# A change to a kernel

A Trainium2 kernel in raw Bass. Each change is traced through the code before it is run; then its result is given, and at the end why.

## The inputs

From the reference program:

~~~python
kernel_name = 'mk_adj_resnorm_d4_adj_r2_8dc669'
~~~

The reference program's inputs, by name, type and shape:

~~~text
x: float32 [32, 256, 256]
adj: float32 [32, 256, 256]
nodemask: bool [32, 256]
L0_gnn_W: float32 [256, 512]
L1_gnn_W1: float32 [256, 256]
L1_gnn_b1: float32 [256]
L1_gnn_W2: float32 [256, 256]
L1_gnn_b2: float32 [256]
L1_gnn_W3: float32 [256, 256]
L1_gnn_b3: float32 [256]
L2_gnn_W_qkv: float32 [256, 1536]
L2_gnn_W_out: float32 [512, 256]
L2_gnn_b_out: float32 [256]
L3_gnn_W_qk: float32 [128, 256]
L3_gnn_W_v: float32 [256, 256]
~~~

## The kernel

This version passes the check below. Parts that the changes do not touch are left out, as marked.

~~~python
from contextlib import ExitStack
import numpy as np
import concourse.bass as bass
from concourse import mybir
F32 = mybir.dt.float32
F32R = mybir.dt.float32r
ALU = mybir.AluOpType
ACT = mybir.ActivationFunctionType
AX = mybir.AxisListType
def graph_blocks_kernel(nc, x_d, adj_d, nodemask, xT_d, adjT_d, w0_d, w123_d, L1_b1, L1_b2, L1_b3, wqkv_d, wout_d,
                        L2_bout, w3_d, out):
    G, N, F = out.shape
    P = 128
    NT = N // P
# ... lines 15 to 23 left out
    BIG = 2.0 ** 100
    L3C = 2 * D + F
    HALF = 16
    assert (N, F, PAIRS, G % 2) == (256, 256, 4, 0)
    out_d = out.rearrange("g (n p) f -> g p n f", p=P)
    ctx = ExitStack()
    with ctx:
        def sb(name, shape, dt=F32):
            return ctx.enter_context(nc.sbuf_tensor(name, shape, dt))
        def sem(name):
            return ctx.enter_context(nc.semaphore(name))
        def sems(name, n=2):
            return [sem(f"{name}_{i}") for i in range(n)]
        w123_raw = sb("w123_raw", [P, 3, FT, F])
        work = sb("work", [P, 2, 2 * NT * 2 * N])
# ... lines 39 to 44 left out
        one = sb("one", [1, 1])
# ... lines 46 to 52 left out
        mask_all_u8 = sb("mask_all_u8", [G, N], nodemask.dtype)
        mask_all = sb("mask_all", [G, N])
        mask_col = sb("mask_col", [P, NT, G])
        big_col = sb("big_col", [P, NT, G])
        mask_row = sb("mask_row", [P, 2, N], nodemask.dtype)
        x_sb = sb("x_sb", [P, 2, NT, F])
        adj_sb = sb("adj_sb", [P, 2, NT, N])
        xT_sb = sb("xT_sb", [P, 2, FT, N])
        adjT_sb = sb("adjT_sb", [P, 2, NT, N])
        exp_adj = sb("exp_adj", [P, NT, N])
        adj_junk = sb("adj_junk", [P, NT, N])
        deg = sb("deg", [P, NT])
        rdeg = sb("rdeg", [P, NT])
        extra = sb("extra", [P, 2, NT, N])
        minus_big = sb("minus_big", [P, 2, NT, N])
        sb("space_0", [P, HALF])
        adjT = [sb(f"adjT_{s}", [P, ADJS, NT, N], F32R) for s in "hl"]
        sb("space_1", [P, HALF])
        fT = [sb(f"fT_{s}", [P, FT, N], F32R) for s in "hl"]
# ... lines 72 to 76 left out
        hid = sb("hid", [P, FT, N])
        hidT = [sb(f"hidT_{s}", [P, FT, N], F32R) for s in "hl"]
# ... lines 79 to 81 left out
        x2T = [sb(f"x2T_{s}", [P, FT, N], F32R) for s in "hl"]
        v_sb = sb("v_sb", [P, NT, INNER])
        w0_raw = v_sb
        qkT = [sb(f"qkT_{s}", [P, 2, 2, N + HALF], F32R)[:, :, :, 0:N] for s in "hl"]
# ... lines 86 to 89 left out
        probT = work[:, 1].rearrange("p (a h j i) -> p a h j i", a=2, h=2, j=NT)
        sb("space_2", [P, HALF // 2])
        oT = [sb(f"oT_{s}", [P, PAIRS, N], F32R) for s in "hl"]
        x3_pre = sb("x3_pre", [P, NT, F])
        x3 = sb("x3", [P, NT, F])
        x3T = [sb(f"x3T_{s}", [P, FT, N], F32R) for s in "hl"]
        qkv3 = sb("qkv3", [P, NT, L3C])
        w3_raw = qkv3
        k3 = sb("k3", [P, NT, 2, D], F32R)
        gate_junk = sb("gate_junk", [P, NT, 2, D])
        minus_gate = sb("minus_gate", [P, NT])
# ... lines 101 to 108 stand in the diff
        wout_raw = y_sb.rearrange("p b t f -> p (b t) f")
        early_sup, early_hidT = ([o[:, 2 * i:2 * i + 2] for o in oT] for i in range(2))
        def fT_of(g):
            return x3T if g == 1 else fT
        def sup_of(g):
            return early_sup if g == 1 else sup
        def hid_of(g):
            return x3_pre if g == 1 else hid
        def hidT_of(g):
            return early_hidT if g == 1 else hidT
        bn = sb("bn", [P, 4, NT, 6])
# ... lines 120 to 133 left out
        ADJK = 4
        GATE_ROW = 5
        GATE_COL = 5
        SUP = (5, 4, 1)
        HID = (1, 5)
        QK = (3, 6, 1, 0)
        SCORES = (2, 6, 4, 0)
        PROBT = ((6, 1), (7, 6), (2, 3), (5, 0))
        PV = (6, 7, 1, 0)
        MASK = 0
        def bank(n):
# ... lines 145 to 150 stand in the diff
        (dma_mask, dma_w3, dma_wqkv, dma_wout, dma_biases) = (
# ... lines 152 to 157 stand in the diff
        act_x3, act_y = sem("act_x3"), sem("act_y")
        (pe_mask, pe_w0, pe_w3, pe_xT, pe_adjT, pe_sup0, pe_self, pe_agg, pe_gcn, pe_x2T, pe_v,
         pe_qk, pe_scores, pe_probT, pe_pv, pe_y, pe_x3T, pe_proj3, pe_adjk, pe_gate_row, pe_gate_col) = (
            sem(n) for n in ("pe_mask", "pe_w0", "pe_w3", "pe_xT", "pe_adjT", "pe_sup0", "pe_self", "pe_agg",
                             "pe_gcn", "pe_x2T", "pe_v", "pe_qk", "pe_scores", "pe_probT", "pe_pv",
                             "pe_y", "pe_x3T", "pe_proj3", "pe_adjk", "pe_gate_row", "pe_gate_col"))
        pe_sup, pe_hid = sems("pe_sup", 3), sems("pe_hid")
        (act_w, act_mask, act_mask_fp, act_xT, act_adjT, act_deg, act_exp_adj, act_minus_big, act_sup0, act_self,
         act_x1_hi, act_x2T, act_v, act_qk, act_exp, act_probT, act_oT, act_x3T, act_qkv3, act_gate_exp,
         act_gate_col) = (
            sem(n) for n in ("act_w", "act_mask", "act_mask_fp", "act_xT", "act_adjT", "act_deg", "act_exp_adj",
                             "act_minus_big", "act_sup0", "act_self", "act_x1_hi", "act_x2T", "act_v", "act_qk",
                             "act_exp", "act_probT", "act_oT", "act_x3T", "act_qkv3", "act_gate_exp",
                             "act_gate_col"))
        act_sup, act_hid, act_hid_hi = sems("act_sup", 3), sems("act_hid"), sems("act_hid_hi")
        (dve_w, dve_xT, dve_adjT, dve_deg, dve_rdeg, dve_adj_sum, dve_extra, dve_sup0, dve_agg, dve_x1_pre,
         dve_x1_b3, dve_x1_lo, dve_x2_pre, dve_x2_bout, dve_x2T, dve_qk, dve_scores, dve_rsum, dve_prob, dve_oT,
         dve_x3_pre, dve_x3T, dve_k3_hi, dve_k3, dve_gate,
         dve_gate_shift, dve_gate_rsum, dve_gate_prob, dve_x4_pre, dve_y) = (
            sem(n) for n in ("dve_w", "dve_xT", "dve_adjT", "dve_deg", "dve_rdeg", "dve_adj_sum", "dve_extra",
                             "dve_sup0", "dve_agg", "dve_x1_pre", "dve_x1_b3", "dve_x1_lo", "dve_x2_pre",
                             "dve_x2_bout", "dve_x2T", "dve_qk", "dve_scores", "dve_rsum", "dve_prob", "dve_oT",
                             "dve_x3_pre", "dve_x3T", "dve_k3_hi", "dve_k3", "dve_gate", "dve_gate_shift",
                             "dve_gate_rsum", "dve_gate_prob", "dve_x4_pre", "dve_y"))
        dve_sup, dve_hid, dve_x = sems("dve_sup", 3), sems("dve_hid"), sems("dve_x", 3)
        dve_bn, dve_mv = sems("dve_bn", 4), sems("dve_mv", 4)
        def once(g):
            return min(g + 1, G)
# ... lines 186 to 189 left out
        def live(g):
            return 0 <= g < G
        def loaded(g):
            return 16 * (g // 2 + 1)
        def x3_done(eng, g):
            if g < ACT_X3:
                reuse(eng, act_x3, once(g))
            else:
                eng.wait_ge(dve_x[2], g - ACT_X3 + 1)
        def y_done(eng, g):
            if g < ACT_Y:
                reuse(eng, act_y, once(g))
            else:
                eng.wait_ge(dve_y, g - ACT_Y + 1)
        def reuse(eng, semaphore, n):
            if n > 0:
                eng.wait_ge(semaphore, n)
# ... lines 207 to 212 stand in the diff
        def _(sp):
            def fetch(dst, src, g, semaphore):
                sp.dma_start(dst[:, g % 2], src[bass.ds(g, 1)].rearrange("g p n f -> (g p) n f")) \
                    .then_inc(semaphore[g % 2], 16)
            def load_x(g):
                fetch(xT_sb, xT_d, g, dma_xT)
            def load_adjT(g):
                fetch(adjT_sb, adjT_d, g, dma_adjT)
            def load_adj(g):
                fetch(adj_sb, adj_d, g, dma_adj)
            def load_nodes(g):
                fetch(x_sb, x_d, g, dma_x)
                sp.dma_start(mask_row[:, g % 2], nodemask[bass.ds(g, 1)].broadcast_to([P, N])) \
                    .then_inc(dma_mask_row[g % 2], 16)
            def load_rest(g):
                load_adjT(g)
                load_adj(g)
                load_nodes(g)
            def load(g):
                reuse(sp, dve_x1_pre, once(g - 2))
                reuse(sp, dve_adjT, once(g - 2))
                reuse(sp, dve_xT, once(g - 2))
                reuse(sp, dve_adj_sum, once(g - 2))
                reuse(sp, act_deg, once(g - 2))
                reuse(sp, dve_extra, once(g - 2))
# ... lines 238 to 243 stand in the diff
                sp.dma_start(out_d[bass.ds(g, 1)].rearrange("g p n f -> (g p) n f"), y_sb[:, b]) \
                    .then_inc(dma_out[b], 16)
            sp.dma_start(mask_all_u8[:, :], nodemask).then_inc(dma_mask, 16)
            load_x(0)
            def load_w0(half):
                sp.dma_start(w0_raw[:, :, (1 - half) * F:(2 - half) * F], w0_d[half]).then_inc(dma_w0[half], 16)
            def load_w123(i):
                sp.dma_start(w123_raw[:, i], w123_d[i]).then_inc(dma_w123[i], 16)
            load_w0(0)
            load_w0(1)
# ... lines 254 to 261 left out
            sp.dma_start(b1_col[:, :], L1_b1.rearrange("(k p) -> p k", p=P), allow_slow_non_contiguous=True) \
                .then_inc(dma_biases, 16)
            sp.dma_start(b2_col[:, :], L1_b2.rearrange("(k p) -> p k", p=P), allow_slow_non_contiguous=True) \
                .then_inc(dma_biases, 16)
            sp.dma_start(b3_row[:, :], L1_b3.rearrange("(a f) -> a f", a=1).broadcast_to([P, F])) \
                .then_inc(dma_biases, 16)
            sp.dma_start(bout_row[:, :], L2_bout.rearrange("(a f) -> a f", a=1).broadcast_to([P, F])) \
                .then_inc(dma_biases, 16)
            load_adj(1)
            load_nodes(1)
            sp.dma_start(wqkv_raw[:, :, :], wqkv_d).then_inc(dma_wqkv, 16)
# ... lines 273 to 280 stand in the diff
                sp.wait_ge(dma_out[b], 16 * (G // 2))
        @block.gpsimd
        def _(pool):
            nc.gpsimd.memset(one[:, :], 1.0)
            nc.gpsimd.memset(eps[:, :], LN_EPS)
            nc.gpsimd.memset(minus_half[:, :], -0.5).then_inc(pool_const, 1)
            nc.gpsimd.memset(ident[:, :], 0.0).then_inc(pool_ident, 1)
            pool.wait_ge(pool_ident, 1)
            nc.gpsimd.affine_select(out=ident[:, :], in_=ident[:, :], compare_op=ALU.not_equal, fill=1.0,
                                    base=0, pattern=[[-1, P]], channel_multiplier=1).then_inc(pool_ident, 1)
            pool.wait_ge(pool_const, 1)
            def norm_rstd(k, g):
# ... lines 293 to 300 left out
                if k >= 2 and g < (ACT_X3, ACT_Y)[k - 2]:
                    nc.gpsimd.tensor_scalar(minus_mean[:, k - 2], mv[:, k, :, 0], -1.0, None, ALU.mult) \
# ... lines 303 to 305 left out
                    nc.gpsimd.tensor_tensor(centre[:, k - 2], minus_mean[:, k - 2], rstd[:, k], ALU.mult) \
# ... lines 307 to 338 left out
        def _(act):
# ... lines 340 to 377 left out
            def degrees(g):
# ... lines 379 to 381 left out
                reuse(act, dve_rdeg, once(g - 1))
# ... lines 383 to 386 left out
            def adj_exp(g):
# ... lines 388 to 390 left out
                reuse(act, dve_extra, once(g - 1))
                nc.scalar.activation(exp_adj[:, :, :], adj_sb[:, g % 2], ACT.Exp, scale=-1.0) \
                    .then_inc(act_exp_adj, 1)
            def mask_bias(g):
# ... lines 395 to 399 left out
                for t in range(NT):
                    last = nc.scalar.activation(minus_big[:, g % 2, t], mask_row[:, g % 2], ACT.Copy,
                                                bias=-BIG, scale=big_col[:, t, g:g + 1])
                last.then_inc(act_minus_big, 1)
            def sup0_hi(g):
# ... lines 405 to 410 left out
                else:
                    reuse(act, pe_gcn, once(g - 1))
                    act.wait_ge(pe_sup0, once(g))
                copy(sup_of(g)[0][:, :, :], halves(bank(SUP0))).then_inc(act_sup0, 1)
            def self_copy(g):
# ... lines 416 to 418 left out
                reuse(act, dve_agg, once(g - 1))
# ... lines 420 to 430 left out
            def hidden(layer, g):
# ... lines 432 to 436 left out
                for h in range(FT):
                    last = nc.scalar.activation(hid_of(g)[:, h], bank(HID[layer])[:, h * N:(h + 1) * N], ACT.Relu,
                                                bias=(b1_col, b2_col)[layer][:, h:h + 1])
# ... lines 440 to 462 left out
            def exps(g, p, i):
# ... lines 464 to 466 left out
                for h in range(2):
                    last = nc.scalar.activation(prob[:, p % 2, i, h], prob[:, p % 2, i, h], ACT.Exp,
                                                bias=shift[:, p % 2, h, i:i + 1], scale=-1.0,
# ... lines 470 to 476 left out
            def out_hi(g, p):
# ... lines 478 to 480 left out
                copy(oT[0][:, p], bank(PV[p])[:, 0:N]).then_inc(act_oT, 1)
            def x3_hi(g):
                if not live(g):
                    return
                act.wait_ge(pe_x3T, once(g))
                copy(x3T[0][:, :, :], halves(bank(X3T))).then_inc(act_x3T, 1)
            def tail_qkv(g):
                if not live(g):
                    return
                act.wait_ge(pe_proj3, once(g))
                copy(qkv3[:, :, :], bank2(PROJ3)[:, :, 0:L3C]).then_inc(act_qkv3, 1)
            def gate_exps(g):
# ... lines 493 to 504 stand in the diff
                    return
                act.wait_ge(pool_centre[k - 2], once(g))
                if k == 2:
                    reuse(act, dve_x4_pre, once(g - 1))
                if k == 3:
                    reuse(act, dma_out[g % 2], 16 * (g // 2))
                src, dst = ((x3_pre, x3), (x4_pre, y_sb[:, g % 2]))[k - 2]
                for t in range(NT):
                    last = nc.scalar.activation(dst[:, t], src[:, t], ACT.Identity,
                                                bias=centre[:, k - 2, t:t + 1], scale=rstd[:, k, t:t + 1])
                last.then_inc(act_y if k == 3 else act_x3, 1)
            def slot(s):
                probs_t(s - 3, 2, 0)
                probs_t(s - 3, 2, 1)
                hidden(0, s - 1)
                hidden_hi(0, s - 1)
                probs_t(s - 3, 3, 0)
                probs_t(s - 3, 3, 1)
                out_hi(s - 3, 2)
                x_hi(s)
# ... lines 525 to 534 stand in the diff
                adj_exp(s)
                exps(s - 2, 1, 1)
                mask_bias(s - 1)
                adj_hi(s)
                norm_apply(3, s - 5)
                sup_hi(2, s - 1)
                sup0_hi(s)
# ... lines 542 to 548 stand in the diff
                probs_t(s - 2, 1, 1)
                x2_hi(s - 1)
                norm_apply(2, s - 3)
                exps(s - 2, 2, 0)
                exps(s - 2, 2, 1)
                out_hi(s - 2, 0)
                x3_hi(s - 3)
                x1_hi(s)
                exps(s - 2, 3, 0)
                qk_hi(s - 1, 0)
                exps(s - 2, 3, 1)
# ... lines 560 to 563 left out
            def first_graphs():
# ... lines 565 to 676 left out
                tail_qkv(0)
                sup_hi(0, 3)
                qk_hi(2, 1)
                probs_t(1, 2, 0)
                probs_t(1, 2, 1)
                probs_t(1, 3, 0)
                hidden(0, 3)
                probs_t(1, 3, 1)
                x_hi(4)
                hidden_hi(0, 3)
                out_hi(1, 2)
                out_hi(1, 3)
                adj_hi(4)
                gate_exps(0)
                sup_hi(1, 3)
                exps(2, 0, 0)
                exps(2, 0, 1)
                exps(2, 1, 0)
                exps(2, 1, 1)
                qk_hi(2, 2)
                hidden(1, 3)
                hidden_hi(1, 3)
                self_copy(4)
                adj_exp(4)
                sup_hi(2, 3)
                mask_bias(3)
# ... lines 703 to 709 stand in the diff
                probs_t(2, 1, 0)
                probs_t(2, 1, 1)
                norm_apply(2, 1)
                exps(2, 2, 0)
                exps(2, 2, 1)
                x3_hi(1)
                x1_hi(4)
                out_hi(2, 0)
                out_hi(2, 1)
                exps(2, 3, 0)
# ... lines 720 to 724 left out
            def last_graphs():
                probs_t(G - 2, 2, 0)
                probs_t(G - 2, 2, 1)
                probs_t(G - 2, 3, 0)
                probs_t(G - 2, 3, 1)
                qk_hi(G - 1, 2)
                norm_apply(3, G - 4)
                exps(G - 1, 0, 0)
                out_hi(G - 2, 2)
                exps(G - 1, 0, 1)
                out_hi(G - 2, 3)
                exps(G - 1, 1, 0)
                exps(G - 1, 1, 1)
# ... lines 738 to 744 stand in the diff
                exps(G - 1, 2, 0)
                exps(G - 1, 2, 1)
                x3_hi(G - 2)
                exps(G - 1, 3, 0)
                values(G - 1)
                exps(G - 1, 3, 1)
                tail_qkv(G - 2)
                out_hi(G - 1, 0)
                out_hi(G - 1, 1)
                probs_t(G - 1, 2, 0)
# ... lines 755 to 759 left out
                gate_exps(G - 2)
                gate_column(G - 2)
                x3_hi(G - 1)
                tail_qkv(G - 1)
                gate_exps(G - 1)
                gate_column(G - 1)
# ... lines 766 to 771 left out
        def _(dve):
            V_ = nc.vector
            def f32(ap):
                return ap.bitcast(F32)
            def lo(dst, src, hi_part):
                return V_.tensor_tensor(dst, src, f32(hi_part), ALU.subtract)
# ... lines 778 to 796 left out
            def norm_sums(k, src):
                for t in range(NT):
                    last = V_.bn_stats(out=bn[:, k, t], in_=src[:, t])
                last.then_inc(dve_bn[k], 1)
            def norm_stats(k, g):
# ... lines 802 to 805 left out
                if k == 1:
                    dve.wait_ge(dve_x2_pre, once(g))
                if k == 2:
                    dve.wait_ge(dve_x3_pre, once(g))
                if k == 3:
                    dve.wait_ge(dve_x4_pre, once(g))
                norm_sums(k, (x1_pre, x2_pre, x3_pre, x4_pre)[k])
            def norm_mean(k, g):
# ... lines 814 to 816 left out
                for t in range(NT):
                    last = V_.bn_aggr(out=mv[:, k, t], in_=bn[:, k, t])
                last.then_inc(dve_mv[k], 1)
            def norm_apply(k, g):
# ... lines 821 to 824 left out
                if k == 2:
                    dve.wait_ge(dve_x4_pre, once(g - 1))
                if k == 3:
                    dve.wait_ge(dma_out[g % 2], 16 * (g // 2))
                for t in range(NT):
                    last = V_.tensor_scalar(dst[:, t], src[:, t], mv[:, k, t, 0:1], rstd[:, k, t:t + 1],
                                            ALU.subtract, ALU.mult)
# ... lines 832 to 842 left out
            def degrees(g):
# ... lines 844 to 846 left out
                V_.tensor_scalar(rdeg[:, :], deg[:, :], DEG_EPS, None, ALU.max).then_inc(dve_deg, 1)
                dve.wait_ge(dve_deg, once(g))
                V_.reciprocal(rdeg[:, :], rdeg[:, :]).then_inc(dve_rdeg, 1)
            def adj_sum(g):
# ... lines 851 to 853 left out
                V_.tensor_tensor(exp_adj[:, :, :], exp_adj[:, :, :], adj_sb[:, g % 2], ALU.add) \
                    .then_inc(dve_adj_sum, 1)
            def adj_extra(g):
# ... lines 857 to 861 left out
                reuse(dve, dve_prob, nth2(g - 2, 3, 1))
                dve.wait_ge(dve_adj_sum, once(g))
                for t in range(NT):
                    last = V_.scalar_tensor_tensor(out=extra[:, g % 2, t], in0=mask_row[:, g % 2],
                                                   scalar=mask_col[:, t, g:g + 1], in1=exp_adj[:, t],
                                                   op0=ALU.mult, op1=ALU.mult)
# ... lines 868 to 873 left out
            def aggregate(g):
# ... lines 875 to 879 left out
                for t in range(NT):
                    last = V_.scalar_tensor_tensor(out=x1_pre[:, t], in0=bank(AGG)[:, t * F:(t + 1) * F],
                                                   scalar=rdeg[:, t:t + 1], in1=self_part[:, t],
                                                   op0=ALU.mult, op1=ALU.add)
                last.then_inc(dve_agg, 1)
            def relu_residual(g):
# ... lines 886 to 889 left out
                V_.scalar_tensor_tensor(out=x1_pre[:, :, :], in0=x1_pre[:, :, :], scalar=0.0, in1=x_sb[:, g % 2],
                                        op0=ALU.max, op1=ALU.add).then_inc(dve_x1_pre, 1)
            def bias_sum(dst, src, row):
                return V_.tensor_tensor(dst, src, row[:, :].unsqueeze(1).broadcast_to([P, NT, F]), ALU.add)
# ... lines 894 to 918 left out
            def gcn_out(g):
# ... lines 920 to 922 left out
                V_.tensor_tensor(x2_pre[:, :, :], halves(bank(GCN)), x1_b3[:, :, :], ALU.add) \
                    .then_inc(dve_x2_pre, 1)
# ... lines 925 to 934 left out
            def scores(g, p, i):
# ... lines 936 to 939 left out
                for h in range(2):
                    last = V_.tensor_tensor_reduce(
                        out=prob[:, p % 2, i, h], in0=bank(SCORES[p] + h)[:, i * N:(i + 1) * N],
# ... lines 943 to 945 left out
            def recip_sums(g, p):
# ... lines 947 to 950 left out
                V_.reciprocal(rsum[:, p % 2], psum_exp[:, p % 2]).then_inc(dve_rsum, 1)
            def probs(g, p, h):
# ... lines 953 to 956 left out
                for i in range(NT):
                    last = V_.scalar_tensor_tensor(out=prob[:, p % 2, i, h], in0=prob[:, p % 2, i, h],
                                                   scalar=rsum[:, p % 2, h, i:i + 1], in1=extra[:, g % 2, i],
                                                   op0=ALU.mult, op1=ALU.add)
                last.then_inc(dve_prob, 1)
            def out_lo(g, p):
# ... lines 963 to 965 left out
                lo(oT[1][:, p], bank(PV[p])[:, 0:N], oT[0][:, p]).then_inc(dve_oT, 1)
            def attention_out(g):
# ... lines 968 to 972 left out
                V_.tensor_tensor(x3_pre[:, :, :], halves(bank(Y)), x2_bout[:, g % 2], ALU.add) \
# ... lines 974 to 979 left out
            def tail_k(g):
# ... lines 981 to 983 left out
                V_.tensor_copy(k3[:, :, 0], qkv3[:, :, D:2 * D]).then_inc(dve_k3_hi, 1)
                dve.wait_ge(dve_k3_hi, once(g))
                lo(k3[:, :, 1], qkv3[:, :, D:2 * D], k3[:, :, 0]).then_inc(dve_k3, 1)
            def tail_gate(g):
                if not live(g):
                    return
                dve.wait_ge(pe_adjk, once(g))
                for t in range(NT):
                    last = V_.tensor_tensor_reduce(
                        out=gate_junk[:, t], in0=bank(ADJK)[:, t * P:(t + 1) * P].rearrange("p (a d) -> p a d", a=2),
                        in1=qkv3[:, t, 0:D].unsqueeze(1).broadcast_to([P, 2, D]), scale=-QK_SCALE, scalar=0.0,
                        op0=ALU.mult, op1=ALU.add, accum_out=minus_gate[:, t:t + 1])
                last.then_inc(dve_gate, 1)
# ... lines 997 to 1016 stand in the diff
                    last = V_.scalar_tensor_tensor(out=x4_pre[:, t], in0=qkv3[:, t, 2 * D:L3C],
                                                   scalar=gate_col[:, t:t + 1], in1=x3[:, t],
                                                   op0=ALU.mult, op1=ALU.add)
                last.then_inc(dve_x4_pre, 1)
            def slot(s):
                scores(s - 4, 0, 0)
# ... lines 1023 to 1035 stand in the diff
                probs(s - 4, 0, 0)
# ... lines 1037 to 1042 stand in the diff
                attention_out(s - 5)
                adj_lo(s - 2)
                sup_lo(2, s - 3)
                norm_stats(2, s - 5)
                probs(s - 4, 1, 1)
                gcn_out(s - 3)
                sup0_lo(s - 2)
                norm_mean(2, s - 5)
                norm_stats(1, s - 3)
                norm_mean(1, s - 3)
                aggregate(s - 2)
# ... lines 1054 to 1176 left out
                qk_lo(1, 0)
                probs(0, 3, 0)
                probs(0, 3, 1)
                adj_sum(2)
                qk_lo(1, 1)
                out_lo(0, 1)
                adj_extra(2)
            def last_graphs():
                scores(G - 3, 0, 0)
                hidden_lo(0, G - 2)
                out_lo(G - 4, 2)
                scores(G - 3, 0, 1)
                scores(G - 3, 1, 0)
                gate_maximum(G - 5)
                out_lo(G - 4, 3)
                scores(G - 3, 1, 1)
                x_lo(G - 1)
                sup_lo(1, G - 2)
                recip_sums(G - 3, 0)
                x1_bias(G - 2)
                probs(G - 3, 0, 0)
                hidden_lo(1, G - 2)
                degrees(G - 1)
                qk_lo(G - 3, 2)
                recip_sums(G - 3, 1)
                gate_probs(G - 5)
                probs(G - 3, 0, 1)
                probs(G - 3, 1, 0)
                probs(G - 3, 1, 1)
                adj_lo(G - 1)
# ... lines 1207 to 1239 left out
                probs(G - 3, 2, 1)
                probs(G - 3, 3, 0)
                probs(G - 3, 3, 1)
                norm_mean(3, G - 5)
                out_lo(G - 3, 1)
                qk_lo(G - 2, 1)
                x1_bias(G - 1)
                tail_gate(G - 4)
                hidden_lo(0, G - 1)
                scores(G - 2, 0, 0)
                scores(G - 2, 0, 1)
                scores(G - 2, 1, 0)
                scores(G - 2, 1, 1)
                gate_maximum(G - 4)
                gate_probs(G - 4)
                out_lo(G - 3, 2)
                sup_lo(1, G - 1)
                recip_sums(G - 2, 0)
                adj_extra(G - 1)
                out_lo(G - 3, 3)
                probs(G - 2, 0, 0)
                probs(G - 2, 0, 1)
                qk_lo(G - 2, 2)
                hidden_lo(1, G - 1)
                recip_sums(G - 2, 1)
                attention_out(G - 3)
                norm_stats(2, G - 3)
                sup_lo(2, G - 1)
                probs(G - 2, 1, 0)
                norm_mean(2, G - 3)
                gcn_out(G - 1)
                probs(G - 2, 1, 1)
                norm_stats(1, G - 1)
                norm_mean(1, G - 1)
                qk_lo(G - 2, 3)
# ... lines 1275 to 1303 left out
                gate_maximum(G - 3)
# ... lines 1305 to 1309 left out
                gate_probs(G - 3)
# ... lines 1311 to 1336 left out
                gate_maximum(G - 2)
                x2_bias(G - 1)
                norm_apply(3, G - 3)
                gate_probs(G - 2)
# ... lines 1341 to 1350 left out
                gate_maximum(G - 1)
                gate_probs(G - 1)
# ... lines 1353 to 1362 left out
        def _(pe):
# ... lines 1364 to 1376 left out
            def block_of(i, size=P):
                return slice(i * size, (i + 1) * size)
            def transpose_tiles(dst, src):
                for r in range(2):
                    for t in range(2):
                        last = nc.tensor.transpose(dst[:, r * N + t * P:r * N + (t + 1) * P],
                                                   src[:, t, block_of(r)], ident[:, :])
# ... lines 1384 to 1387 left out
            def nodes_product(dst, left, right, part, late=LEFT_LATE):
                for t in range(NT):
                    last = product(dst[:, t * F:(t + 1) * F],
                                   [(cut(left, A, k, block_of(t)), cut(right, A, k)) for k in range(FT)],
# ... lines 1392 to 1396 left out
            def mask_columns():
                pe.wait_ge(act_mask_fp, 1)
                for t in range(NT):
                    last = nc.tensor.transpose(bank(MASK)[:, t * G:(t + 1) * G], mask_all[:, block_of(t)],
                                               ident[0:G, 0:G])
                last.then_inc(pe_mask, 1)
            def support0(g, part):
                if not live(g):
                    return
                if part == HI:
                    weights(g, W0)
                    reuse(pe, act_oT, nth(g - 3, 3))
                    pe.wait_ge(act_xT, once(g))
                    reuse(pe, dve_oT, nth(g - 3, 3))
# ... lines 1411 to 1415 left out
            def self_product(g):
# ... lines 1417 to 1420 left out
                reuse(pe, act_self, once(g - 1))
# ... lines 1422 to 1424 left out
            def aggregate(g, part):
                if not live(g):
                    return
                if part == HI:
# ... lines 1429 to 1431 left out
                    reuse(pe, dve_scores, nth2(g - 2, 0, 1))
# ... lines 1433 to 1437 left out
            def mix(g, part):
                if not live(g):
                    return
                if part == HI:
                    pe.wait_ge(act_x1_hi, once(g))
                    reuse(pe, dve_x2_pre, once(g - 1))
                else:
                    pe.wait_ge(dve_x1_lo, once(g))
                last = nodes_product(bank(SUP[0]), fT_of(g), [a[:, g % ADJS] for a in adjT], part)
                if part == LO:
                    last.then_inc(pe_sup[0], 1)
            def support(layer, g, part):
                if not live(g):
                    return
                if part == HI:
                    weights(g, W1 + layer)
# ... lines 1454 to 1459 stand in the diff
                else:
                    if layer == 1:
                        pe.wait_ge(dve_hid[0], once(g))
                    if layer == 2:
                        pe.wait_ge(dve_hid[1], once(g))
                last = nodes_product(bank(SUP[layer]), hidT_of(g), [w[:, layer] for w in w123], part)
                if part == LO:
                    last.then_inc(pe_sup[layer], 1)
            def hidden(layer, g, part):
                if not live(g):
                    return
                if part == HI:
                    pe.wait_ge(act_sup[layer], once(g))
                    if layer == 0:
                        weights(g, W1)
                        reuse(pe, act_qkv3, once(g - 3))
# ... lines 1476 to 1498 left out
            def values(g, part):
# ... lines 1500 to 1511 left out
                for t in range(NT):
                    last = product(bank(VALUES + t), [(cut(x2T, A, k, block_of(t)), cut(wqkv, A, k, 2)) for k in range(FT)],
# ... lines 1514 to 1516 left out
            def qk(g, p):
# ... lines 1518 to 1520 left out
                if (p, g) == (2, 31):
                    reuse(pe, act_qkv3, once(g - 2))
                    pe.wait_ge(dve_x2T, once(g))
                else:
                    pe.wait_ge(dve_x2T, once(g))
                    if p == 1:
                        reuse(pe, dve_oT, nth(g - 1, p - 1))
                    if p == 2:
                        reuse(pe, act_oT, nth(g - 1, p))
                        reuse(pe, dve_oT, nth(g - 1, p))
                    if p == 0:
                        pe.wait_ge(act_x2T, once(g))
                for i in range(2):
                    last = product(bank(QK[p])[:, i * N:(i + 1) * N],
                                   [(cut(wqkv, A, k, i, block_of(p)), cut(x2T, A, k)) for k in range(FT)])
                last.then_inc(pe_qk, 1)
            def scores(g, p):
                if not live(g):
                    return
                if (p, g) == (0, 0):
                    pe.wait_ge(act_self, once(g + 2))
                    pe.wait_ge(dve_qk, nth(g, 0))
                else:
                    pe.wait_ge(dve_qk, nth(g, p))
                    if p == 0:
                        reuse(pe, act_probT, nth2(g - 1, p + 2, 1))
                    if p == 1:
                        reuse(pe, dve_oT, nth(g - 1, p))
# ... lines 1549 to 1555 stand in the diff
                        for h in range(2):
                            rows = slice(h * D, (h + 1) * D)
                            last = mm(bank(SCORES[p] + h)[:, i * N:(i + 1) * N],
                                      qkT[left][rows, p % 2, 0, block_of(i)], qkT[right][rows, p % 2, 1],
                                      start=n == 0 and i == 0, stop=n == 2 and i == NT - 1)
                last.then_inc(pe_scores, 1)
            def probs_t(g, p, h):
                if not live(g):
                    return
                if (p, h, g) == (0, 0, 31):
                    pe.wait_ge(dve_prob, nth2(g, 0, 0))
                else:
# ... lines 1568 to 1575 left out
                    if p == 3 and h == 1:
                        reuse(pe, act_qkv3, once(g - 1))
                transpose_tiles(bank(PROBT[p][h]), prob[:, p % 2, :, h]).then_inc(pe_probT, 1)
            def attend(g, p):
# ... lines 1580 to 1595 left out
                for k in range(NT):
                    for h in range(2):
                        last = mm(bank(PV[p])[h * D:(h + 1) * D, 0:N], v_sb[:, k, (2 * p + h) * D:(2 * p + h + 1) * D],
                                  probT[:, p % 2, h, k], start=k == 0, stop=k == NT - 1)
                last.then_inc(pe_pv, 1)
            def project_out(g, part):
# ... lines 1602 to 1610 left out
                for t in range(NT):
                    last = product(bank(Y)[:, t * F:(t + 1) * F],
                                   [(cut(oT, A, p, block_of(t)), cut(wout, A, p)) for p in ((0, 1, 2), (3,))[part]],
# ... lines 1614 to 1622 left out
            def tail_project(g, part):
# ... lines 1624 to 1631 left out
                for t in range(NT):
                    last = product(bank(PROJ3 + t)[:, 0:L3C],
                                   [(cut(x3T, A, k, block_of(t)), cut(w3, A, k)) for k in range(FT)],
# ... lines 1635 to 1637 left out
            def tail_adj_k(g):
                if not live(g):
                    return
                pe.wait_ge(dve_k3, once(g))
                for t in range(NT):
                    at = t * P
                    for k in range(NT):
                        mm(bank(ADJK)[:, at:at + 2 * D], adjT[0][:, g % ADJS, k, block_of(t)],
                           k3[:, k].rearrange("p a d -> p (a d)"), start=k == 0, stop=False)
                    for k in range(NT):
                        last = mm(bank(ADJK)[:, at:at + D], adjT[1][:, g % ADJS, k, block_of(t)], k3[:, k, 0],
# ... lines 1649 to 1655 stand in the diff
                    last = nc.tensor.transpose(bank(GATE_ROW)[0:1, t * P:(t + 1) * P], minus_gate[:, t:t + 1],
# ... lines 1657 to 1669 stand in the diff
                tail_adj_k(s - 5)
                hidden(0, s - 2, LO)
                probs_t(s - 4, 2, 0)
                probs_t(s - 4, 2, 1)
                probs_t(s - 4, 3, 0)
                probs_t(s - 4, 3, 1)
                scores(s - 3, 0)
# ... lines 1677 to 1683 stand in the diff
                support0(s - 1, HI)
                hidden(1, s - 2, HI)
                hidden(1, s - 2, LO)
                support0(s - 1, LO)
                self_product(s - 1)
                project_out(s - 4, HI)
                project_out(s - 4, LO)
                support(2, s - 2, HI)
                support(2, s - 2, LO)
                values(s - 3, HI)
                gcn_out(s - 2, HI)
                gcn_out(s - 2, LO)
                values(s - 3, LO)
# ... lines 1697 to 1703 stand in the diff
                x2_transpose(s - 2)
                probs_t(s - 3, 1, 1)
                scores(s - 3, 2)
                scores(s - 3, 3)
                attend(s - 3, 0)
                attend(s - 3, 1)
                x3_transpose(s - 4)
                qk(s - 2, 0)
                tail_project(s - 4, HI)
                mix(s - 1, HI)
                mix(s - 1, LO)
# ... lines 1715 to 1827 left out
                qk(2, 1)
            def last_graphs():
                hidden(0, G - 1, HI)
                tail_adj_k(G - 4)
                hidden(0, G - 1, LO)
                probs_t(G - 3, 2, 0)
                probs_t(G - 3, 2, 1)
                probs_t(G - 3, 3, 0)
                probs_t(G - 3, 3, 1)
                scores(G - 2, 0)
# ... lines 1838 to 1844 stand in the diff
                qk(G - 2, 2)
                hidden(1, G - 1, HI)
                hidden(1, G - 1, LO)
                project_out(G - 3, HI)
                project_out(G - 3, LO)
                support(2, G - 1, HI)
                support(2, G - 1, LO)
                values(G - 2, LO)
# ... lines 1853 to 1859 stand in the diff
                probs_t(G - 2, 1, 1)
                scores(G - 2, 2)
                scores(G - 2, 3)
                x2_transpose(G - 1)
                attend(G - 2, 0)
                attend(G - 2, 1)
                x3_transpose(G - 3)
                qk(G - 1, 0)
                tail_project(G - 3, HI)
                tail_project(G - 3, LO)
                qk(G - 1, 1)
                qk(G - 1, 2)
                probs_t(G - 2, 2, 0)
                probs_t(G - 2, 2, 1)
                probs_t(G - 2, 3, 0)
                probs_t(G - 2, 3, 1)
                scores(G - 1, 0)
                scores(G - 1, 1)
# ... lines 1878 to 1888 stand in the diff
                probs_t(G - 1, 1, 1)
                scores(G - 1, 2)
                scores(G - 1, 3)
                values(G - 1, HI)
                x3_transpose(G - 2)
                values(G - 1, LO)
                tail_project(G - 2, HI)
                tail_project(G - 2, LO)
                attend(G - 1, 0)
                attend(G - 1, 1)
# ... lines 1899 to 1905 left out
                gate_row(G - 2)
                project_out(G - 1, HI)
                project_out(G - 1, LO)
                gate_column(G - 2)
# ... lines 1910 to 1917 left out
                gate_row(G - 1)
                keep_busy(7, 11)
                gate_column(G - 1)
# ... lines 1921 to 1957 left out
~~~

## The check

Each version is built for the chip and then run in the instruction-level simulator with its race detector on. The run must end, and the outputs must be finite and agree with the reference within bounds. A version can fail by a data race, a semaphore race, a deadlock, NaN or inf, wrong values, a read of memory that it has not written, or a refusal by the build. The simulator fills memory that was never written with NaN and refuses most reads of bytes that still belong to an earlier tile.

## Change 1, to the kernel above

~~~diff
--- before.py
+++ after.py
@@ -101,8 +101,9 @@
         gate_shift = sb("gate_shift", [1, 1])
         gate_sum = sb("gate_sum", [1, 1])
         gate_rsum = sb("gate_rsum", [1, 1])
-        gate_exp = sb("gate_exp", [1, N])
-        gate_prob = sb("gate_prob", [1, N])
+        gate_row = sb("gate_row", [1, P, NT])
+        gate_exp = sb("gate_exp", [1, P, NT])
+        gate_prob = sb("gate_prob", [1, P, NT])
         gate_col = sb("gate_col", [P, NT])
         x4_pre = sb("x4_pre", [P, NT, F])
         y_sb = sb("y_sb", [P, 2, NT, F])
@@ -145,6 +146,8 @@
             return psum[:, n]
         def bank2(n):
             return psum[:, n:n + 2]
+        def psum_row():
+            return bank(GATE_ROW)[0:1, 0:N].rearrange("a (t p) -> a p t", t=NT)
         def halves(ap):
             return ap.rearrange("p (a b) -> p a b", a=2)
         dma_w0, dma_w123 = sems("dma_w0"), sems("dma_w123", 3)
@@ -152,6 +155,7 @@
             sem(n) for n in ("dma_mask", "dma_w3", "dma_wqkv", "dma_wout", "dma_biases"))
         dma_x, dma_adj, dma_mask_row, dma_out = (sems(n) for n in ("dma_x", "dma_adj", "dma_mask_row", "dma_out"))
         dma_xT, dma_adjT = sems("dma_xT"), sems("dma_adjT")
+        dma_gate_row, dma_gate_col = sem("dma_gate_row"), sem("dma_gate_col")
         pool_const, pool_ident = sem("pool_const"), sem("pool_ident")
         pool_var, pool_rstd = sems("pool_var", 4), sems("pool_rstd", 4)
         pool_minus, pool_centre = sems("pool_minus"), sems("pool_centre")
@@ -207,6 +211,7 @@
         W0, W1, W2, W3TH, W_QKV, W_OUT, W_LAST = 1, 3, 4, 5, 6, 8, 9
         BIAS_DMAS = 4
         FIRST, LAST = 5, G + 1
+        DMA_GATE = G - 2
         ACT_X3, ACT_Y = G - 2, G - 3
         block = ctx.enter_context(nc.Block())
         @block.sync
@@ -238,6 +243,14 @@
                 reuse(sp, act_minus_big, once(g - 2))
                 load_x(g)
                 load_rest(g)
+            def turn_gate(g):
+                sp.wait_ge(dve_gate, once(g))
+                reuse(sp, act_gate_exp, once(g - 1))
+                sp.dma_start(gate_row[:, :, :], minus_gate[:, :]).then_inc(dma_gate_row, 16)
+            def turn_gate_probs(g):
+                sp.wait_ge(dve_gate_prob, once(g))
+                reuse(sp, dve_x4_pre, once(g - 1))
+                sp.dma_start(gate_col[:, :], gate_prob[:, :, :]).then_inc(dma_gate_col, 16)
             def store(g):
                 b = g % 2
                 y_done(sp, g)
@@ -273,8 +286,12 @@
             sp.dma_start(wout_raw[:, :, :], wout_d).then_inc(dma_wout, 16)
             sp.dma_start(w3_raw[:, :, :], w3_d).then_inc(dma_w3, 16)
             for k in range(2, G + 6):
+                if 0 <= k - 5 < DMA_GATE:
+                    turn_gate(k - 5)
                 if live(k):
                     load(k)
+                if 0 <= k - 5 < DMA_GATE:
+                    turn_gate_probs(k - 5)
                 if live(k - 6):
                     store(k - 6)
             for b in range(2):
@@ -493,12 +510,13 @@
                 if not live(g):
                     return
                 act.wait_ge(dve_gate_shift, once(g))
-                nc.scalar.activation(gate_exp[:, :], bank(GATE_ROW)[0:1, 0:N], ACT.Exp, bias=gate_shift[:, :],
+                row = gate_row if g < DMA_GATE else psum_row()
+                nc.scalar.activation(gate_exp[:, :, :], row[:, :, :], ACT.Exp, bias=gate_shift[:, :],
                                      scale=-1.0, accum_out=gate_sum[:, :]).then_inc(act_gate_exp, 1)
             def gate_column(g):
-                if not live(g):
-                    return
-                act.wait_ge(pe_gate_col, once(g))
+                if g < DMA_GATE:
+                    return
+                act.wait_ge(pe_gate_col, g - DMA_GATE + 1)
                 copy(gate_col[:, :], bank(GATE_COL)[:, 0:NT]).then_inc(act_gate_col, 1)
             def norm_apply(k, g):
                 if not live(g) or g >= (ACT_X3 if k == 2 else ACT_Y):
@@ -525,10 +543,10 @@
                 degrees(s)
                 exps(s - 2, 0, 0)
                 out_hi(s - 3, 3)
-                gate_exps(s - 4)
                 sup_hi(1, s - 1)
                 exps(s - 2, 0, 1)
                 qk_hi(s - 2, 2)
+                gate_exps(s - 4)
                 exps(s - 2, 1, 0)
                 hidden(1, s - 1)
                 hidden_hi(1, s - 1)
@@ -542,7 +560,6 @@
                 values(s - 2)
                 self_copy(s)
                 qk_hi(s - 2, 3)
-                gate_column(s - 4)
                 probs_t(s - 2, 0, 0)
                 probs_t(s - 2, 0, 1)
                 probs_t(s - 2, 1, 0)
@@ -703,7 +720,6 @@
                 sup0_hi(4)
                 values(2)
                 qk_hi(2, 3)
-                gate_column(0)
                 probs_t(2, 0, 0)
                 probs_t(2, 0, 1)
                 x2_hi(3)
@@ -738,7 +754,6 @@
                 gate_exps(G - 3)
                 qk_hi(G - 1, 3)
                 probs_t(G - 1, 0, 0)
-                gate_column(G - 3)
                 probs_t(G - 1, 0, 1)
                 probs_t(G - 1, 1, 0)
                 probs_t(G - 1, 1, 1)
@@ -997,20 +1012,29 @@
             def gate_maximum(g):
                 if not live(g):
                     return
-                dve.wait_ge(pe_gate_row, once(g))
-                V_.tensor_reduce(gate_shift[:, :], bank(GATE_ROW)[0:1, 0:N], AX.X, ALU.min).then_inc(dve_gate_shift, 1)
+                if g < DMA_GATE:
+                    dve.wait_ge(dma_gate_row, 16 * once(g))
+                    V_.tensor_reduce(gate_shift[:, :], gate_row.rearrange("a p t -> a (p t)"), AX.X, ALU.min) \
+                        .then_inc(dve_gate_shift, 1)
+                else:
+                    dve.wait_ge(pe_gate_row, g - DMA_GATE + 1)
+                    V_.tensor_reduce(gate_shift[:, :], bank(GATE_ROW)[0:1, 0:N], AX.X, ALU.min) \
+                        .then_inc(dve_gate_shift, 1)
             def gate_probs(g):
                 if not live(g):
                     return
                 dve.wait_ge(act_gate_exp, once(g))
                 V_.reciprocal(gate_rsum[:, :], gate_sum[:, :]).then_inc(dve_gate_rsum, 1)
                 dve.wait_ge(dve_gate_rsum, once(g))
-                V_.tensor_scalar(gate_prob[:, :], gate_exp[:, :], gate_rsum[:, :], None, ALU.mult) \
+                V_.tensor_scalar(gate_prob[:, :, :], gate_exp[:, :, :], gate_rsum[:, :], None, ALU.mult) \
                     .then_inc(dve_gate_prob, 1)
             def tail_out(g):
                 if not live(g):
                     return
-                dve.wait_ge(act_gate_col, once(g))
+                if g < DMA_GATE:
+                    dve.wait_ge(dma_gate_col, 16 * once(g))
+                else:
+                    dve.wait_ge(act_gate_col, g - DMA_GATE + 1)
                 y_done(dve, g - 1)
                 x3_done(dve, g)
                 for t in range(NT):
@@ -1023,13 +1047,12 @@
                 hidden_lo(0, s - 3)
                 scores(s - 4, 0, 1)
                 out_lo(s - 5, 2)
-                gate_maximum(s - 6)
                 x1_bias(s - 3)
                 out_lo(s - 5, 3)
-                gate_probs(s - 6)
                 scores(s - 4, 1, 0)
                 sup_lo(1, s - 3)
                 x_lo(s - 2)
+                gate_maximum(s - 6)
                 scores(s - 4, 1, 1)
                 recip_sums(s - 4, 0)
                 qk_lo(s - 4, 2)
@@ -1037,6 +1060,7 @@
                 probs(s - 4, 0, 1)
                 degrees(s - 2)
                 hidden_lo(1, s - 3)
+                gate_probs(s - 6)
                 adj_sum(s - 2)
                 recip_sums(s - 4, 1)
                 probs(s - 4, 1, 0)
@@ -1454,6 +1478,7 @@
                     if layer == 2:
                         reuse(pe, dve_qk, nth(g - 1, layer))
                     if layer == 1:
+                        reuse(pe, dve_gate, once(g - 3))
                         pe.wait_ge(act_hid_hi[0], once(g))
                     if layer == 2:
                         pe.wait_ge(act_hid_hi[1], once(g))
@@ -1549,7 +1574,6 @@
                     if p == 3:
                         pe.wait_ge(act_probT, nth2(g, p - 3, 1))
                     if p == 2:
-                        reuse(pe, act_gate_col, once(g - 2))
                         pe.wait_ge(dve_x2_pre, once(g + 1))
                 for n, (left, right) in enumerate(ALL):
                     for i in range(NT):
@@ -1649,7 +1673,7 @@
                                   start=False, stop=k == NT - 1)
                 last.then_inc(pe_adjk, 1)
             def gate_row(g):
-                if not live(g):
+                if g < DMA_GATE:
                     return
                 pe.wait_ge(dve_gate, once(g))
                 for t in range(NT):
@@ -1657,13 +1681,12 @@
                                                ident[:, :])
                 last.then_inc(pe_gate_row, 1)
             def gate_column(g):
-                if not live(g):
+                if g < DMA_GATE:
                     return
                 pe.wait_ge(dve_gate_prob, once(g))
                 pe.wait_ge(act_gate_exp, once(g))
-                pe.wait_ge(dve_x2_pre, once(g + 3))
                 for t in range(NT):
-                    last = nc.tensor.transpose(bank(GATE_COL)[:, t:t + 1], gate_prob[:, block_of(t)], one[:, :])
+                    last = nc.tensor.transpose(bank(GATE_COL)[:, t:t + 1], gate_prob[:, :, t], one[:, :])
                 last.then_inc(pe_gate_col, 1)
             def slot(s):
                 hidden(0, s - 2, HI)
@@ -1677,7 +1700,6 @@
                 scores(s - 3, 1)
                 attend(s - 4, 2)
                 attend(s - 4, 3)
-                gate_row(s - 5)
                 support(1, s - 2, HI)
                 support(1, s - 2, LO)
                 qk(s - 3, 2)
@@ -1697,7 +1719,6 @@
                 aggregate(s - 1, HI)
                 aggregate(s - 1, LO)
                 qk(s - 3, 3)
-                gate_column(s - 5)
                 probs_t(s - 3, 0, 0)
                 probs_t(s - 3, 0, 1)
                 probs_t(s - 3, 1, 0)
@@ -1838,7 +1859,6 @@
                 scores(G - 2, 1)
                 attend(G - 3, 2)
                 attend(G - 3, 3)
-                gate_row(G - 4)
                 support(1, G - 1, HI)
                 support(1, G - 1, LO)
                 values(G - 2, HI)
@@ -1853,7 +1873,6 @@
                 gcn_out(G - 1, HI)
                 gcn_out(G - 1, LO)
                 qk(G - 2, 3)
-                gate_column(G - 4)
                 probs_t(G - 2, 0, 0)
                 probs_t(G - 2, 0, 1)
                 probs_t(G - 2, 1, 0)
@@ -1878,11 +1897,9 @@
                 tail_adj_k(G - 3)
                 attend(G - 2, 2)
                 attend(G - 2, 3)
-                gate_row(G - 3)
                 project_out(G - 2, HI)
                 project_out(G - 2, LO)
                 qk(G - 1, 3)
-                gate_column(G - 3)
                 probs_t(G - 1, 0, 0)
                 probs_t(G - 1, 0, 1)
                 probs_t(G - 1, 1, 0)
~~~

### Trace

1. Hunks in order.
 - 101: adds `gate_row` [1,P,NT]; `gate_exp`, `gate_prob` become [1,P,NT].
 - 145, 152: `psum_row()` views bank 5; adds `dma_gate_row`, `dma_gate_col`.
 - 207: `DMA_GATE = G - 2`.
 - 238, 273: SP gains `turn_gate` and `turn_gate_probs`, called around `load(k)`.
 - 493: ACT `gate_exps` picks its source; `gate_column` acts only from G-2.
 - 525: `gate_exps(s - 4)` moves behind `qk_hi(s - 2, 2)`.
 - 542, 703, 738: ACT `gate_column` calls go.
 - 997: DVE `gate_maximum`, `gate_probs`, `tail_out` change waits and shapes.
 - 1023, 1037: `gate_maximum`, `gate_probs` move later.
 - 1454: `support(1)` waits on `dve_gate` of g-3.
 - 1549: `scores(g, 2)` loses its `act_gate_col` wait.
 - 1649, 1657: PE gate transposes act only from G-2; `gate_column` loses the `dve_x2_pre` wait and uses `gate_prob[:, :, t]`.
 - 1677 to 1878: PE calls for smaller g go.

2. Space and names. Each [1,256] fp32 tensor takes 1024 bytes per partition; only `gate_row` is new, so growth is 1 KiB. The total cannot be formed from the printed lines. PE's `def gate_row` is local to its own function, so DVE, ACT and SP still see the tensor. Two semaphores join roughly 140; the core has 256, of which some are reserved.

3. Element order. Is one layout used throughout? The first DMA walks `minus_gate[:, :]` as p then t into `gate_row[0,p,t]`, 256 elements each side. ACT writes `gate_exp[0,p,t]`. The second DMA walks `gate_prob[0,p,t]` into `gate_col[p,t]`. For G-2 and G-1, `"a (t p) -> a p t"` reads column t*128+p into the same position, and `gate_prob[:, :, t]` is a [1,128] row of step 2, transposed into column t. The minimum does not depend on order. All layouts agree.

4. Legality. Both DMAs touch SBUF only, from SP, without a cast. Partitions are dim 0 on both sides: 128 on one, 1 on the other; the last dim is contiguous. The Trainium skill's page "DMA: Bandwidth & Descriptors" warns about later dims that step partitions, and neither side has one. The pairs [1,128,2] and [128,2] hold equal counts but differ in rank; whether the builder insists on equal shapes is not printed. ACT may read strided fp32 PSUM.

5. `minus_gate` reuse. The DMA for g reads it, and `tail_gate(g + 1)` rewrites it with only a `pe_adjk` wait. What closes the read? DVE `gate_maximum(g)` waits `dma_gate_row` at 16*(g+1). The printed tail has `tail_gate(G - 4)`, then `gate_maximum(G - 4)`, with the next graph's gate later. For g=0 the count is 16, for g=10 it is 176, for G-3 it is 16*(G-2). Full completion includes the source reads. Closed.

6. `gate_row` reuse. `turn_gate(g)` waits `act_gate_exp` at g. The ACT read of g-1 has ended, and ACT had waited `dve_gate_shift`, so the DVE read has ended too. This also keeps two DMAs on the semaphore from overlapping.

7. `gate_prob` and `gate_col`. `turn_gate_probs(g)` waits `dve_gate_prob` g+1 and `dve_x4_pre` g, so old `gate_col` readers are done. The DMA's read of `gate_prob` ends before `tail_out(g)` passes `16 * once(g)`. `norm_mean(3, G - 5)` precedes `gate_probs(G - 4)` in the printed tail, so `tail_out(G - 5)` must precede it as well. `gate_exp` is rewritten after `dve_gate_shift` g+2, which DVE issues behind `gate_probs(g)`. At the switch, ACT's `gate_col` copy follows `pe_gate_col` 1, which follows `gate_probs(G - 2)`; that stands behind `norm_apply(3, G - 3)`, hence behind `tail_out(G - 3)`.

8. Can SP block everything? Align ACT slot S, PE slot S+1, DVE slot S+2. `dve_gate` for g comes about the start of S=g+4. At k=5 SP waits `dve_gate` 1, about S=4; load(5) is needed from S=5 (`x_hi(5)`). Its older waits, such as `act_minus_big` 4 from `mask_bias(3)` in S=4, already place it there. Then `turn_gate_probs(0)` waits for S=4 work. At k=12, `turn_gate(7)` waits for S=11 and load(12) serves S=12. At k=G+2, g=G-3 and nothing is loaded. `store(G - 5)` falls at k=G+1, before `turn_gate(G - 3)`, so `norm_apply(3, G - 3)` is not held by a later gate. No cycle appears.

9. Moved calls in slot S. ACT reaches `gate_exps(S-4)` after `sup_hi(1, S-1)` and `qk_hi(S-2, 2)`. DVE reaches `gate_maximum(S-4)` after `sup_lo(1, S-1)` and `x_lo(S)`. Their ACT producers stand before `gate_exps`. PE's `qk(.., 2)` stands behind `support(1)`, which of the gate's semaphores needs only `dve_gate`. `gate_probs` stands behind `hidden_lo(1, S-1)`, whose ACT work follows `gate_exps`, and that in turn needs only `gate_maximum`. Forward progress holds.

10. Bank 4 (`ADJK`). The removed `gate_row` wait used to let DVE finish reading before `support(1)` wrote bank 4. The new wait for `support(1, s-2)` is g-3 = s-5, exactly `tail_adj_k(s - 5)`: g=3 waits 1, g=12 waits 10, g=G-1 waits G-3. For g≤2 the count is ≤0 and `reuse` skips it.

11. Bank 4 at the tail. After `tail_adj_k(G - 3)` no `support` remains, and both `gate_row(G - 3)` and the `act_gate_col` wait before `scores(G - 1, 2)` are gone. What orders DVE's `tail_gate(G - 3)` read with that write? `probs_t(G - 1, 0, 0)` through `(1, 1)` sit between on PE and wait on `dve_prob` of G-1. If DVE issues `tail_gate(G - 3)` before those `probs`, as the slot order does, they cover it. Those DVE lines are left out.

12. Bank 5. In the slot, `probs_t(.., 3, 0)`, then `hidden(1)`, then `scores(s - 3, 2)` (banks 4, 5), then `mix(s - 1)` remain, among others. `scores(g, 2)` keeps `dve_x2_pre` at g+2, and the gate readers of bank 5 no longer exist there. Between the dropped `dve_x2_pre` wait and that score stand `probs_t` on banks 6, 1, 7, 6. Bank 6 and 7 scores are covered by `dve_prob`; full waits for `probs_t` and the banks of Y and GCN are left out.

13. Counts for G-2 and G-1: `pe_gate_row`, `pe_gate_col`, `act_gate_col` reach 1 and 2, matching `g - DMA_GATE + 1`. `dve_gate_shift` and `act_gate_exp` still advance once per graph.

14. Forecast: a pass. The riskiest new access is the DMA read of `minus_gate` against the next `tail_gate`, closed by `dve.wait_ge(dma_gate_row, 16 * once(g))`. What remains is a possible race on bank 4 or on a bank formerly covered by the removed PE waits, then the builder's view of the DMA shapes.

Verdict before the run: it passes the check (chance of passing: 72 in 100).

### Result

The version deadlocked.

~~~text
DeadlockException: Deadlock detected!
simulate(): machine quiescent with 55 timeline(s) still parked — deadlock:
  core 0 I-11862: parked on SemWait { wait: SyncWait { sync_type: semaphore, id: 188, ant_name: Some("act_sup_1"), wait_mode: sem_ge_imm, wait_value: Some(4), wait_reg: None }, receive_overhead_ns: 29 }
  core 0 I-120:
~~~

## Trying a fix

The message, cut after I-120:, shows a wait for `act_sup_1` at 4, which only ACT's `sup_hi(1, 3)` supplies. ACT's `first_graphs` still runs `gate_exps(0)` before it, waiting for `dve_gate_shift` 1. The change moved DVE's `gate_maximum(s - 6)` behind `sup_lo(1, s - 3)`; in slot 6 that wants `sup_hi(1, 3)`: a cycle. `gate_exps(0)` must follow `sup_hi(1, 3)`; behind `qk_hi(2, 2)` mirrors the slot.

The tail has the same slip. In ACT slot G the moved `gate_exps(G - 4)` follows `qk_hi(G - 2, 2)`, likely waiting for PE's `qk(G - 2, 2)`, which waits for `dve_oT` from `out_lo(G - 3, 2)`. DVE's `gate_probs(G - 4)` stands before that `out_lo` and waits for `gate_exps(G - 4)`. It belongs behind `hidden_lo(1, G - 1)`, as in the slot.

~~~diff
--- before.py
+++ after.py
@@ -705,5 +705,4 @@
                 out_hi(1, 3)
                 adj_hi(4)
-                gate_exps(0)
                 sup_hi(1, 3)
                 exps(2, 0, 0)
@@ -712,4 +711,5 @@
                 exps(2, 1, 1)
                 qk_hi(2, 2)
+                gate_exps(0)
                 hidden(1, 3)
                 hidden_hi(1, 3)
@@ -1276,5 +1276,4 @@
                 scores(G - 2, 1, 1)
                 gate_maximum(G - 4)
-                gate_probs(G - 4)
                 out_lo(G - 3, 2)
                 sup_lo(1, G - 1)
@@ -1286,4 +1285,5 @@
                 qk_lo(G - 2, 2)
                 hidden_lo(1, G - 1)
+                gate_probs(G - 4)
                 recip_sums(G - 2, 1)
                 attention_out(G - 3)
~~~

ACT now supplies `sup_hi(1, 3)` before it waits for `gate_maximum(0)`, and DVE issues `out_lo(G - 3, 2)` before it waits for `gate_exps(G - 4)`. Both orders match the slots, and no count or tensor size changes. `gate_probs(0)` still follows `hidden_lo(1, 3)`, whose ACT work follows `gate_exps(0)`. A hidden race on bank 4 or on another bank after the removed PE waits, or a cycle through left-out tail lines, remains possible; a pass is still somewhat more likely. Chance of passing: 66 in 100.

The patched version passed the check.

The run confirms that the machine no longer stops and that the check passes; the patched version was not run on a chip. The patch cures the fault by reordering calls and keeps the whole change. It gives up `gate_exps(0)` and `gate_probs(G - 4)` running earlier in their lists. No run tested the tail hunk alone, so the second cycle is not proven; the waits inside `qk_hi`, `sup_hi`, `sup_lo` and `out_lo` stand in left-out lines. That `sup_lo(1, 3)` waits for `sup_hi(1, 3)` is read from the names and from the reported count, and the cut message does not say which engine was parked there.

## Why change 1 failed

The rule comes from the code: each engine meets its waits in program order, so the calls of all engines, taken in list order and joined by their waits, must not form a cycle. Before the change, `gate_maximum(s - 6)` stood ahead of `sup_lo(1, s - 3)`, which kept the start-up order safe. A chip would hang too, since the ScalarE and VectorE queues are strict FIFO by the Trainium skill.

The trace in hindsight. Step 9 went wrong. It tested the moved calls only in the steady slot and closed with "Forward progress holds." It assumed that the unrolled start and end keep the slot's order, while the diff moves `gate_exps(s - 4)` in `slot` alone. The printed `first_graphs` of ACT had to be laid beside DVE's new `slot(6)`.

Step 8's "No cycle appears" speaks of SP's part alone. The printed end of DVE's list, laid against `reuse(pe, dve_oT, nth(g - 1, p))`, would have pointed to the likely second cycle.

Step 11 left a possible bank 4 race open for G-3. It was not the reported fault, and the patched version passed with the race detector on and those lines unchanged.

To carry over. When a call that waits on another engine is moved inside a software-pipelined slot, compare its new neighbours with every unrolled prologue and epilogue list on the partner engines, at the trips where one engine is in the slot and the other is not.
